# A change to a kernel

A Trainium2 kernel in raw Bass. Each change is traced through the code before it is run; then its result is given, and at the end why.

## The inputs

From the reference program:

~~~python
kernel_name = 'mk_xattn_seq_d2_seqx_r4_ddf4c1'
~~~

The reference program's inputs, by name, type and shape:

~~~text
x: float32 [4, 512, 256]
ctx_768: float32 [4, 1601, 192]
L0_xattn_Wq1: float32 [256, 1024]
L0_xattn_Wk1: float32 [256, 1024]
L0_xattn_Wv1: float32 [256, 1024]
L0_xattn_Wo1: float32 [1024, 256]
L0_xattn_bo1: float32 [256]
L0_xattn_Wq2: float32 [256, 1024]
L0_xattn_Wk2: float32 [192, 1024]
L0_xattn_Wv2: float32 [192, 1024]
L0_xattn_Wo2: float32 [1024, 256]
L0_xattn_bo2: float32 [256]
L0_xattn_Wp: float32 [256, 2048]
L0_xattn_bp: float32 [2048]
L0_xattn_Wf: float32 [1024, 256]
L0_xattn_bf: float32 [256]
L0_xattn_g1: float32 [256]
L0_xattn_b1: float32 [256]
L0_xattn_g2: float32 [256]
L0_xattn_b2: float32 [256]
L0_xattn_g3: float32 [256]
L0_xattn_b3: float32 [256]
L1_xattn_sq_w: float32 [256, 256]
L1_xattn_sk_w: float32 [256, 256]
L1_xattn_sv_w: float32 [256, 256]
L1_xattn_so_w: float32 [256, 256]
L1_xattn_so_b: float32 [256]
L1_xattn_cq_w: float32 [256, 256]
L1_xattn_ck_w: float32 [192, 256]
L1_xattn_cv_w: float32 [192, 256]
L1_xattn_co_w: float32 [256, 256]
L1_xattn_co_b: float32 [256]
L1_xattn_n1_g: float32 [256]
L1_xattn_n1_b: float32 [256]
L1_xattn_n2_g: float32 [256]
L1_xattn_n2_b: float32 [256]
L1_xattn_n3_g: float32 [256]
L1_xattn_n3_b: float32 [256]
L1_xattn_n4_g: float32 [256]
L1_xattn_n4_b: float32 [256]
L1_xattn_f1_w1: float32 [256, 1024]
L1_xattn_f1_b1: float32 [1024]
L1_xattn_f1_w2: float32 [1024, 256]
L1_xattn_f1_b2: float32 [256]
L1_xattn_f2_w1: float32 [256, 1024]
L1_xattn_f2_b1: float32 [1024]
L1_xattn_f2_w2: float32 [1024, 256]
L1_xattn_f2_b2: float32 [256]
~~~

## The kernel

This version passes the check below. Parts that the changes do not touch are left out, as marked.

~~~python
import math
from contextlib import ExitStack, suppress
from typing import Callable, NamedTuple
import concourse.bass as bass
from concourse import mybir
F32 = mybir.dt.float32
F32R = mybir.dt.float32r
ALU = mybir.AluOpType
ACT = mybir.ActivationFunctionType
AX = mybir.AxisListType
P = 128
B = 4
NQ = 512
# ... lines 14 to 26 left out
BANK = 512
class Attention:
    def __init__(self, name, layer, keys, cross):
        self.name, self.layer, self.keys, self.cross = name, layer, keys, cross
# ... lines 31 to 35 left out
        self.NG = B * self.groups_b
        self.kp = keys + keys % 2
        self.NC = -(-keys // P)
        self.NCP = -(-self.NC // 2)
# ... lines 40 to 47 left out
    def pair(self, cp):
        return [c for c in (2 * cp, 2 * cp + 1) if c < self.NC]
# ... lines 50 to 76 left out
class Program:
# ... lines 78 to 90 left out
        self.maxima = [dram(f"maxima{n}", [32, P], F32) for n in range(2)]
# ... lines 92 to 98 left out
    def sbuf(self, name, shape, dt):
        return self.keep.enter_context(self.nc.sbuf_tensor(name, shape, dt))
# ... lines 101 to 124 left out
    def vcol(self, name, t):
        at = VEC_AT[name] + t
# ... lines 127 to 166 left out
def wide_projection(pr, name, attn, x_in, after=None, x_out=None, fill=False, lead=None):
# ... lines 168 to 171 left out
    cross = a.cross
# ... lines 173 to 177 left out
    LAST = B - 1
# ... lines 179 to 203 left out
    d_tile, d_read, a_tile, a_read = sem("d_tile"), sem("d_read"), sem("a_tile"), sem("a_read")
    HALVES = [slice(0, NQ // 2), slice(NQ // 2, NQ)]
    centred, squared, inverted = sem("centred"), sem("squared"), sem("inverted")
# ... lines 207 to 211 left out
    with ExitStack() as st:
        def sb(what, shape, dt=F32):
            return st.enter_context(nc.sbuf_tensor(f"{name}_{what}", shape, dt))
        weights = []
        def weight(which, p, t, n):
            pair = [sb(f"{which}_{h}", [p, t, n], F32R) for h in ("hi", "lo")]
# ... lines 218 to 257 left out
        for which, hi, lo, p, t, n in weights:
# ... lines 259 to 267 left out
        if after:
# ... lines 269 to 280 left out
            steps += of(LAST, qs)
        else:
            steps = of(0, mean) + split(None, attn[3]) + of(0, var_) + split(attn[3], attn[5]) + of(0, scale + shift)
            def with_lead(b, part):
# ... lines 285 to 296 stand in the diff
                steps += with_lead(b, now[:3]) + of(b + 1, mean) + with_lead(b, now[3:7]) + of(b + 1, var_)
                steps += with_lead(b, now[7:14]) + of(b + 1, scale) + with_lead(b, now[14:18]) + of(b + 1, shift)
                steps += with_lead(b, now[18:])
        def takes_d(kind):
# ... lines 301 to 308 left out
        def d_bank(step):
            return ps[:, d_no[step] % ND, :]
# ... lines 311 to 318 left out
        block = lead.block if lead else st.enter_context(nc.Block())
# ... lines 320 to 336 left out
        def _(sp):
# ... lines 338 to 349 left out
            def store_split(step, scr, m, c0, w):
                n, b = split_no[step], step[2]
                sp.wait_ge(d_read, d_no[step] + 1)
# ... lines 353 to 366 left out
            for step in steps:
# ... lines 368 to 399 left out
                elif kind == "lead_kq":
# ... lines 401 to 408 left out
                    lead.load_kq(sp, m)
                elif kind == "lead_second":
                    lead.load_second(sp, m)
                elif kind == "lead_v":
# ... lines 413 to 415 left out
                    lead.load_v(sp, m)
                elif kind == "lead_store":
                    lead.store_maxima(sp, m)
                elif kind == "lead_load":
# ... lines 420 to 431 stand in the diff
                sp.wait_ge(*stored)
        @block.gpsimd
        def _(pool):
            pr.clear_old(pool)
            if lead:
                lead.pad(pool)
# ... lines 438 to 445 left out
            if lead:
                pool.wait_ge(fill_stored, 16)
                lead.minus(pool, 0, 4)
        @block.tensor
        def _(pe):
            def free_d(step):
                if d_no[step] >= ND:
                    pe.wait_ge(d_read, d_no[step] - ND + 1)
                return d_bank(step)
# ... lines 455 to 458 left out
            for step in steps:
# ... lines 460 to 487 left out
                elif kind == "max":
                    lead.maximum(pe, m, free_d(step)).then_inc(d_tile, 1)
# ... lines 490 to 518 left out
        def _(act):
            for step in steps:
                kind, m, b = step
                if kind == "piece":
                    act.wait_ge(w_raw[m], 16)
                    nc.scalar.copy(pieces[m][1], pieces[m][3]).then_inc(w_hi, 1)
# ... lines 525 to 528 left out
                elif kind == "scale":
                    for n, half in enumerate(HALVES):
                        act.wait_ge(inverted, 2 * b + n + 1)
# ... lines 532 to 545 left out
                elif kind == "context":
# ... lines 547 to 551 left out
                    nc.scalar.copy(c[0][:, m], ctx_raw[:, m]).then_inc(ctx_hi_done, 1)
                elif kind in ("q", "k"):
# ... lines 554 to 559 left out
                    nc.scalar.copy(sp_hi[:, n % SPL, 0:w], d_bank(step)[:, 0:w]).then_inc(hi_done, 1)
                elif kind == "v":
# ... lines 562 to 566 left out
                    nc.scalar.copy(v_sb[0:r, n % VPL, hf * vw:(hf + 1) * vw], a_bank(step)[0:r]).then_inc(a_read, 1)
        @block.vector
        def _(dve):
            for step in steps:
# ... lines 571 to 582 left out
                elif kind == "residual":
# ... lines 584 to 586 left out
                    for t in range(KT):
                        dve.wait_ge(d_tile, d_no["after", t, b] + 1)
                        nc.vector.scalar_tensor_tensor(out=xb[:, t, :], in0=d_bank(("after", t, b)),
# ... lines 590 to 592 left out
                    dve.sem_inc(d_read, KT)
                elif kind == "mean":
                    if b == 0 and after:
                        dve.wait_ge(w_split, split_by[after[1]])
                    stat = d_bank(step)
# ... lines 598 to 602 left out
                    dve.wait_ge(centred, 2 * b + 2)
                    dve.sem_inc(d_read, 1)
                elif kind == "var":
                    nc.vector.tensor_scalar(var[:], d_bank(step), EPS, None, ALU.add).then_inc(d_read, 1)
                    dve.wait_ge(d_read, d_no[step] + 1)
# ... lines 608 to 617 stand in the diff
                        for kt in range(KT):
                            last = nc.vector.scalar_tensor_tensor(
                                out=ud[:, kt, half], in0=xc[:, kt, half], scalar=pr.vcol(attn[1], kt),
                                in1=var[:, half], op0=ALU.mult, op1=ALU.mult)
# ... lines 622 to 634 left out
                elif kind in ("q", "k"):
                    n, w = split_no[step], NQ if kind == "q" else k_place(m)[2]
                    dve.wait_ge(hi_done, n + 1)
                    nc.vector.tensor_tensor(sp_lo[:, n % SPL, 0:w], d_bank(step)[:, 0:w],
                                            sp_hi[:, n % SPL, 0:w].bitcast(F32), ALU.subtract).then_inc(d_read, 1)
    d_last = {d_no[step] % ND: d_no[step] + 1 for step in sorted(d_no, key=d_no.get)}
    a_last = {a_no[step] % NA: a_no[step] + 1 for step in sorted(a_no, key=a_no.get)}
    return Drained([(d_read, d_last[n]) for n in range(ND)] + [(a_read, a_last[n]) for n in range(NA)],
# ... lines 643 to 664 left out
def narrow_regions(a):
# ... lines 666 to 668 left out
    late = dead + slot + tile_bytes([P, 4, 4, BANK])
# ... lines 670 to 673 left out
def feed_phase(pr, name, after, ff, attn=None, x_in=None, x_out=None, before=None):
# ... lines 675 to 678 left out
    cross = a is not None and a.cross
# ... lines 680 to 684 left out
    LAST = B - 1
# ... lines 686 to 724 left out
        return kind in ("after", "mean", "var", "q", "k", "out") or (kind == "gate" and geglu)
    def takes_a(kind):
        return kind in ("gate", "v")
# ... lines 728 to 733 left out
    EARLY = 0
# ... lines 735 to 749 left out
    d_tile, d_read, a_tile, a_read = sem("d_tile"), sem("d_read"), sem("a_tile"), sem("a_read")
    HALVES = [slice(0, NQ // 2), slice(NQ // 2, NQ)]
    x_summed, centred = sem("x_summed"), sem("centred")
    squared, inverted, rooted, scaled = sem("squared"), sem("inverted"), sem("rooted"), sem("scaled")
# ... lines 754 to 758 left out
    with ExitStack() as st:
        room_at, room_ends = narrow_regions(before) if before and not geglu else ({}, {})
        region_of = {what: region for region, tiles in FEED_PLACES.get(name, {}).items() for what in tiles}
        def put(what, shape, dt, at):
            with ExitStack() as below:
                if at:
                    below.enter_context(nc.sbuf_tensor(f"{name}_below_{what}", [P, at // 4], F32))
                return below.enter_context(nc.sbuf_tensor(f"{name}_{what}", shape, dt))
        def sb(what, shape, dt=F32):
            if not before:
                return st.enter_context(nc.sbuf_tensor(f"{name}_{what}", shape, dt))
            if geglu:
                starts[what] = 1024 * WP_AT[what]
                return put(what, shape, dt, starts[what])
            region = region_of.get(what, "top")
            at = room_at[region]
            room_at[region] += tile_bytes(shape)
            assert room_at[region] <= room_ends[region], (name, what, region)
            starts[what] = at
            return put(what, shape, dt, at)
        starts = {}
        weights = []
        def weight(which, p, t, n):
            pair = [sb(f"{which}_{h}", [p, t, n], F32R) for h in ("hi", "lo")]
# ... lines 783 to 826 left out
        if before:
            with nc.psum_tensor(f"{name}_ps", [P, ND + NA, BANK], F32) as ps:
# ... lines 829 to 834 left out
        for which, hi, lo, p, t, n in weights:
# ... lines 836 to 845 left out
        if before and geglu:
            EARLY = split_by[after[1]]
# ... lines 848 to 850 left out
        elif before:
            EARLY = split_by[attn[5]] if cross else len(pieces) - 1
# ... lines 853 to 901 left out
        def d_bank(step):
            return ps[:, d_no[step] % ND, :]
# ... lines 904 to 928 left out
        def load_second(sp):
            load_o(sp, 1)
# ... lines 931 to 937 left out
        def rest_of_piece(dve, m):
            dve.wait_ge(w_hi, m + 1)
            hi, lo, stacked = pieces[m][1], pieces[m][2], pieces[m][6]
            if stacked:
                nc.vector.tensor_tensor(hi[CREST:P], raw_piece(m)[CREST:P], hi[CREST:P].bitcast(F32),
                                        ALU.subtract).then_inc(w_split, 1)
            else:
                nc.vector.tensor_tensor(lo, raw_piece(m), hi.bitcast(F32), ALU.subtract).then_inc(w_split, 1)
# ... lines 946 to 958 left out
        if before:
            n_early = split_by[ff[3]] if geglu else EARLY
            early, late = range(n_early), range(n_early, EARLY)
# ... lines 962 to 1097 left out
                                last = nc.tensor.matmul(d_bank(("after", t, b)), wo[wi][:, kt, t * P:(t + 1) * P],
                                                        o[0][yi][:, kt], start=(kt + wi + yi == 0),
                                                        stop=(kt == ko - 1 and wi == 1))
# ... lines 1101 to 1256 left out
                        dve.wait_ge(d_tile, d_no["after", t, b] + 1)
                        nc.vector.scalar_tensor_tensor(out=xb[:, t, :], in0=d_bank(("after", t, b)),
                                                       scalar=pr.vcol(after[2], t), in1=x_from[:, t, :],
                                                       op0=ALU.add, op1=ALU.add).then_inc(x_summed, 1)
# ... lines 1261 to 1316 left out
def attend_narrow(pr, name, a, block, ahead):
    nc = pr.nc
    pr.join_phase()
    NC, KP, S, NB, NG = a.NC, a.kp, a.keys, a.NB, a.NG
    SLOTS = 3 if a.cross else 4
    RC = 4
    PAIRS = 2 * 4 * NB
    NI = 2 * PAIRS
    E = 4 * NC
    BANKS = 7
    LEAD = 4 if a.cross else 5
    OS = 3
    T = NG * NC
    HALF = NQ // 2
    LAST = a.chunk_rows(NC - 1)
    NV = 1 + (LAST < P)
    TURN_AT, INVERT_AT = NC + 2, NC + 4 if a.cross else NC + 3
    HIGH_AT = NC + 10 if a.cross else NC + 6
    def pairs_by(tau):
        return min(NG * PAIRS, -(-PAIRS * (NC + LEAD + tau + 1) // NC))
    def cut(tau):
        return (pairs_by(tau - 1) + pairs_by(tau) + 1) // 2
# ... lines 1339 to 1356 left out
    pad_set = sem("pad_set")
    item_done, item_read, max_done, turned = sem("item_done"), sem("item_read"), sem("max_done"), sem("turned")
    max_stored, row_loaded = ([sem(f"{what}{n}") for n in range(2)] for what in ("max_stored", "row_loaded"))
    st_done, exp_done, pv_done, pv_copied = sem("st_done"), sem("exp_done"), sem("pv_done"), sem("pv_copied")
    den_loaded, inv_loaded = ([sem(f"{what}{s}") for s in range(OS)] for what in ("den_loaded", "inv_loaded"))
    inverted, inv_stored, divided = sem("inverted"), sem("inv_stored"), sem("divided")
    sums_turned, inv_turned = sem("sums_turned"), sem("inv_turned")
# ... lines 1364 to 1368 left out
    with ExitStack() as st:
        def sb(what, shape, dt=F32):
            return st.enter_context(nc.sbuf_tensor(f"{name}_{what}", shape, dt))
# ... lines 1372 to 1380 left out
        sums = sb("sums", [P, NQ])
# ... lines 1382 to 1384 left out
        den = sb("den", [P, OS, 16])
        ring = st.enter_context(nc.psum_tensor(f"{name}_ring", [P, BANKS, BANK], F32))
        pv = st.enter_context(nc.psum_tensor(f"{name}_pv", [P, BANK], F32))
# ... lines 1388 to 1393 left out
        def _(sp):
            def load_kq(n):
                s = n % SLOTS
                if n >= SLOTS:
                    sp.wait_ge(st_done, (n - SLOTS + 1) * E)
                k_hi, k_lo = (t[n].rearrange("(j x) s -> x j s", j=2) for t in pr.k[a.name])
                q_hi, q_lo = (t[n].rearrange("(j x) s -> x j s", j=2) for t in pr.q[a.name])
                for part, (k_, q_) in enumerate(((k_hi, q_hi), (k_lo, q_hi), (k_hi, q_lo))):
                    sp.dma_start(words(kst[s][part:P:4]), k_).then_inc(loaded[s], 16)
                    sp.dma_start(words(qst[s][part:P:4]), q_).then_inc(loaded[s], 16)
# ... lines 1404 to 1406 left out
            def load_v(n):
                s, vs, full = n % SLOTS, v_of(n), NC - (LAST < P)
                if n >= SLOTS:
                    sp.wait_ge(pv_done, 2 * (n - SLOTS + 1) * NC)
                sp.dma_start(v[s][:, 0:full, :], vs[:, 0:full, :]).then_inc(v_loaded[s], 16)
                if full < NC:
                    sp.dma_start(v[s][0:LAST, full:NC, :], vs[0:LAST, full:NC, :]).then_inc(v_loaded[s], 16)
            def store_maxima(n):
                sp.wait_ge(turned, n + 1)
                if n >= 2:
                    sp.wait_ge(row_loaded[n % 2], 16 * (n // 2))
                sp.dma_start(pr.maxima[n % 2].rearrange("c (b i) -> b c i", b=4), row_turned[:, n % 2, :])\
                    .then_inc(max_stored[n % 2], 16)
            def load_maxima(n):
                sp.wait_ge(max_stored[n % 2], 16 * (n // 2 + 1))
                sp.dma_start(words(qst[n % SLOTS][63:P:64]),
                             pr.maxima[n % 2][0:16].rearrange("(r j t) i -> r j (t i)", r=2, j=2))\
                    .then_inc(row_loaded[n % 2], 16)
# ... lines 1425 to 1430 left out
            def store_inverses(n):
                if by_turns(n):
                    return
                sp.wait_ge(inverted, n + 1)
# ... lines 1435 to 1438 left out
            def load_inverses(n):
# ... lines 1440 to 1442 left out
                if n >= OS:
                    sp.wait_ge(divided, n - OS + 1)
                rows = pr.inverse[n % 2][0:16].rearrange("(h u c) i -> h u (c i)", h=4, u=1)
                sp.dma_start(inv[:, n % OS, :], rows.to_broadcast([4, 32, NQ])).then_inc(inv_loaded[n % OS], 16)
            def store(n):
# ... lines 1448 to 1453 left out
            def at(step, n):
                if 0 <= n < NG:
                    step(n)
# ... lines 1457 to 1495 left out
        def _(pool):
            pr.clear_old(pool)
            nc.gpsimd.memset(row_max[:], 0.0).then_inc(pad_set, 1)
            def divide(i):
                pool.wait_ge(pv_copied, i + 1)
# ... lines 1501 to 1504 left out
                nc.gpsimd.tensor_tensor(o_full[:, i % OS, :], o_full[:, i % OS, :], inv[:, i % OS, :], ALU.mult)\
                    .then_inc(divided, 1)
            def low_part(i):
# ... lines 1508 to 1514 left out
        def _(pe):
            def bank_free(n):
                if n >= BANKS:
                    of_maxima, m = users[n - BANKS]
                    pe.wait_ge(item_read if of_maxima else exp_done, m + 1)
            def maxima(p0, p1):
                for g in range(2 * p0, 2 * p1):
                    i, j, t, nb, r = item_of(g)
                    if g % NI == 0:
                        pe.wait_ge(loaded[i % SLOTS], 16 * 6 * (i // SLOTS + 1))
                        if i < SLOTS:
                            pe.wait_ge(filled[i], 32)
                    n = item_place(g)
                    bank_free(n)
                    rows, at = slice(64 * r, 64 * r + 63), a.block_at[nb]
                    nc.tensor.matmul(ring[:, n % BANKS, 0:a.blk], qst[i % SLOTS][rows, j, t * P:(t + 1) * P],
                                     kst[i % SLOTS][rows, j, at:at + a.blk], start=True, stop=True)\
                        .then_inc(item_done, 1)
            def scores(i, ch, j):
                if ch == 0 and j == 0:
                    pe.wait_ge(row_loaded[i % 2], 16 * (i // 2 + 1))
                keys = a.chunk_rows(ch)
                for r in range(2):
                    e = i * E + 4 * ch + 2 * j + r
                    n = score_place(e)
                    bank_free(n)
                    rows = slice(64 * r, 64 * r + 64)
                    nc.tensor.matmul(ring[0:keys, n % BANKS, :], kst[i % SLOTS][rows, j, ch * P:ch * P + keys],
                                     qst[i % SLOTS][rows, j, :], start=True, stop=True).then_inc(st_done, 1)
            def values(tau, half):
# ... lines 1545 to 1550 left out
                if ch == 0 and half == 0:
                    pe.wait_ge(v_loaded[i % SLOTS], 16 * NV * (i // SLOTS + 1))
                    if i:
                        pe.wait_ge(pv_copied, i)
# ... lines 1555 to 1577 left out
        def _(act):
# ... lines 1579 to 1582 left out
            def raw_copy(i):
                act.wait_ge(pv_done, 2 * (i + 1) * NC)
                if i >= OS:
                    act.wait_ge(o_lo_done, i - OS + 1)
                nc.scalar.copy(o_full[:, i % OS, :], pv[:]).then_inc(pv_copied, 1)
            def high_part(i):
                if i < NG - 1:
                    act.wait_ge(divided, i + 1)
                else:
                    act.wait_ge(last_divided, 1)
                if i >= OS:
                    act.wait_ge(o_stored[i % OS], 32 * (i // OS))
                nc.scalar.copy(o_hi[:, i % OS, :], o_full[:, i % OS, :]).then_inc(o_hi_done, 1)
# ... lines 1596 to 1599 left out
            for tau in range(T):
# ... lines 1601 to 1605 left out
                if tau >= RC:
                    act.wait_ge(pv_done, 2 * (tau - RC + 1))
# ... lines 1608 to 1617 left out
        def _(dve):
            def turn(i):
                dve.wait_ge(item_read, (i + 1) * NI)
                if NB > 1:
                    nc.vector.reduce_max(row_max[:, i % 2, 0:16], blk_max[:, i % 2], AX.X).then_inc(max_done, 1)
                    dve.wait_ge(max_done, i + 1)
                if i >= 2:
                    dve.wait_ge(max_stored[i % 2], 16 * (i // 2))
                nc.vector.transpose(row_turned[:, i % 2, :], row_max[:, i % 2, :]).then_inc(turned, 1)
            def turn_sums(i):
                dve.wait_ge(pv_copied, i + 1)
                nc.vector.transpose(sums[:], o_full[:, i % OS, :]).then_inc(sums_turned, 1)
            def invert_turned(i):
                n = 1 if a.cross else i + 1
                dve.wait_ge(sums_turned, n)
                if a.cross:
                    dve.wait_ge(inv_stored, 16 * (NG - 1))
                nc.vector.reciprocal(den[:, i % OS, :], sums[:].rearrange("p (k i) -> p k i", i=32)[:, :, 16])\
                    .then_inc(inverted, 1)
                dve.wait_ge(inverted, i + 1)
                if i >= OS:
                    dve.wait_ge(divided, i - OS + 1)
                cols = den[:, i % OS, :].rearrange("p (k o) -> p k o", o=1)
                nc.vector.transpose(inv[:, i % OS, :], cols.to_broadcast([P, 16, 32])).then_inc(inv_turned, 1)
            def invert(i):
                dve.wait_ge(den_loaded[i % OS], 16 * (i // OS + 1))
                nc.vector.reciprocal(den[:, i % OS, :], den[:, i % OS, :]).then_inc(inverted, 1)
            def blocks(g0, g1):
                for g in range(g0, g1):
                    i, j, t, nb, r = item_of(g)
                    c = 8 * r + 4 * j + t
                    dst = blk_max[:, i % 2, c, nb:nb + 1] if NB > 1 else row_max[:, i % 2, c:c + 1]
                    dve.wait_ge(item_done, g + 1)
                    nc.vector.reduce_max(dst, ring[:, item_place(g) % BANKS, 0:a.blk], AX.X).then_inc(item_read, 1)
                    if g % NI == NI - 1:
                        turn(i)
            dve.wait_ge(pad_set, 1)
# ... lines 1655 to 1678 left out
    return End((item_read, NG * NI), {3: (pv_copied, NG)}, stored_by)
def attend_then_feed(pr, attend, names, a, **feed):
    stage = feed_phase(pr, names[1], before=a, **feed)
    block, ahead = next(stage)
    end = attend(pr, names[0], a, block, ahead)
    with suppress(StopIteration):
        stage.send(end)
def project_then_attend(pr, names, a, **projection):
    stage = wide_stage(pr, names[1], a)
    drained = wide_projection(pr, names[0], lead=next(stage), **projection)
    with suppress(StopIteration):
        stage.send(drained)
        next(stage)
def attend_wide(pr, name, a, block, ahead):
    stage = wide_stage(pr, name, a, block, ahead)
# ... lines 1694 to 1696 left out
    return end
def wide_stage(pr, name, a, block=None, ahead=None):
    nc = pr.nc
    if ahead:
# ... lines 1701 to 1736 stand in the diff
    users = bank_order()
    place = {block: n for n, block in enumerate(users)}
    def score_bank(e):
        return place[False, e] % BANKS
    def max_bank(g):
        return place[True, g] % BANKS
# ... lines 1743 to 1747 left out
    minus_set, pad_set = sem("minus_set"), sem("pad_set")
    item_done, item_read, max_done, turned = sem("item_done"), sem("item_read"), sem("max_done"), sem("turned")
    max_stored, row_loaded = ([sem(f"{what}{n}") for n in range(2)] for what in ("max_stored", "row_loaded"))
    st_done, exp_done, pv_done, pv_copied = sem("st_done"), sem("exp_done"), sem("pv_done"), sem("pv_copied")
    pool_sum, dve_sum, merged, den_done = sem("pool_sum"), sem("dve_sum"), sem("merged"), sem("den_done")
    sums_turned, inverted, inv_turned = sem("sums_turned"), sem("inverted"), sem("inv_turned")
    divided, o_hi_done, o_lo_done = sem("divided"), sem("o_hi_done"), sem("o_lo_done")
# ... lines 1755 to 1757 left out
    with ExitStack() as st:
        def sb(what, shape, dt=F32):
            return st.enter_context(nc.sbuf_tensor(f"{name}_{what}", shape, dt))
# ... lines 1761 to 1767 left out
        if LEADS:
            for s in (0, 1, 3):
                slot(s)
            with nc.sbuf_tensor(f"{name}_fill_rows", [32, 2, CROSS1.kp], F32) as fill_room:
# ... lines 1772 to 1775 left out
        def load_kq(sp, n):
            s = n % SLOTS
            if n >= SLOTS:
                sp.wait_ge(st_done, (n - SLOTS + 1) * E)
            (k_hi, k_lo), q_hi = (t[n] for t in pr.k[a.name]), pr.q[a.name][0][n]
            for h in range(2):
                for half, part in enumerate((k_hi, k_lo) if h == 0 else (k_lo, k_hi)):
                    sp.dma_start(words(kst[s][64 * half:64 * half + 64, h]), part[64 * h:64 * h + 64])\
                        .then_inc(loaded[s], 16)
            for half in range(2):
                sp.dma_start(words(qst[s][64 * half:64 * half + 64]), q_hi.rearrange("(h r) s -> r h s", h=2))\
                    .then_inc(loaded[s], 16)
        def load_second(sp, n):
            s, k_hi, q_lo = n % SLOTS, pr.k[a.name][0][n], pr.q[a.name][1][n]
            for dst, src in ((k2[s], k_hi), (q2[s], q_lo)):
                sp.dma_start(words(dst[0:64]), src.rearrange("(h r) s -> r h s", h=2)).then_inc(loaded2[s], 16)
        def load_v(sp, n):
            columns = slice(n % a.groups_b * P, (n % a.groups_b + 1) * P)
            vs = pr.v[a.name][n // a.groups_b][:, :, columns]
            s, full = n % SLOTS, NC - (LAST < P)
            if n >= SLOTS:
                sp.wait_ge(pv_done, (n - SLOTS + 1) * NC)
            sp.dma_start(v[s][:, 0:full, :], vs[:, 0:full, :]).then_inc(v_loaded[s], 16)
            if full < NC:
                sp.dma_start(v[s][0:LAST, full:NC, :], vs[0:LAST, full:NC, :]).then_inc(v_loaded[s], 16)
        def store_maxima(engine, n):
            engine.wait_ge(turned, n + 1)
            if n >= 2:
                engine.wait_ge(row_loaded[n % 2], 16 * (n // 2))
            engine.dma_start(pr.maxima[n % 2].rearrange("c (b i) -> b c i", b=4), row_turned[:, n % 2, :])\
                .then_inc(max_stored[n % 2], 16)
        def load_maxima(engine, n):
            engine.wait_ge(max_stored[n % 2], 16 * (n // 2 + 1))
            engine.dma_start(words(q2[n % SLOTS][64:65]), pr.maxima[n % 2][0:8].rearrange("(o h t) i -> o h (t i)", o=1, h=2))\
                .then_inc(row_loaded[n % 2], 16)
        def pad(pool):
            nc.gpsimd.memset(row_max[:], 0.0).then_inc(pad_set, 1)
            pool.wait_ge(pad_set, 1)
# ... lines 1814 to 1817 left out
        def pair_of(p):
            i, m = divmod(p, PAIRS)
            return i, m // NB, m % NB
        def maximum(pe, g, bank):
            i, t, nb = pair_of(g // 2)
            if g % (2 * PAIRS) == 0:
                pe.wait_ge(loaded[i % SLOTS], 16 * 6 * (i // SLOTS + 1))
            h, at = g % 2, a.block_at[nb]
# ... lines 1826 to 1839 stand in the diff
        drained = None
        if not LEADS:
            for s in (n % SLOTS for n in range(NG - SLOTS, NG)):
                slot(s)
        else:
            drained = yield Lead(block, range(BASE), fill_room, pad, minus, load_kq, load_second, load_v,
                                 store_maxima, load_maxima, maximum, reduce, transpose_row)
        prob = sb("prob", [P, RC, 2, 2, BANK])
        prob_sum = sb("prob_sum", [P, 2, 2, BANK])
        CS = 1 if a.cross else 2
        chunk_sum = sb("chunk_sum", [P, CS, 2, NQ])
        blk_max = sb("blk_max", [P, 2, 8, NB]) if NB > 1 else None
# ... lines 1852 to 1859 stand in the diff
        sums = st.enter_context(nc.psum_tensor(f"{name}_sums", [P, BANK], F32))
        pv = st.enter_context(nc.psum_tensor(f"{name}_pv", [P, BANK], F32))
        def prob_of(w, h):
            return prob[:, w % RC, h]
        @block.sync
        def _(sp):
            def store(sp, n):
# ... lines 1867 to 1869 left out
            def at(step, n):
                if 0 <= n < NG:
                    step(sp, n)
            if ahead:
                load_kq(sp, 0)
                load_second(sp, 0)
                load_kq(sp, 1)
                load_v(sp, 0)
                store_maxima(sp, 0)
                load_maxima(sp, 0)
# ... lines 1880 to 1885 stand in the diff
            for i in range(NG + 3):
                if ahead and i == NG - 1:
                    groups_done(NG - 1)
                    for stored in stored_by(a.groups_b):
                        sp.wait_ge(*stored)
                    ahead.load_first(sp)
                elif ahead and i == NG:
# ... lines 1893 to 1895 left out
                    ahead.load_second(sp)
                if a.cross:
                    at(load_kq, i + SLOTS - 1)
                    at(load_second, i + SLOTS - 1)
# ... lines 1900 to 1910 stand in the diff
                    sp.wait_ge(*stored)
        @block.gpsimd
        def _(pool):
            if ahead:
# ... lines 1915 to 1917 left out
            else:
                for stored in drained.stored:
                    pool.wait_ge(*stored)
                minus(pool, SLOTS - 1, SLOTS)
            def add(i, m):
                cp, h = pool_sums[m]
                pool.wait_ge(exp_done, step_of(i, cp, 1, h) + 1)
                if cp == 1:
                    if i:
                        pool.wait_ge(merged, 2 * i if dve_sums else (i - 1) * 2 + h + 1)
                    other = prob_of(i * NCP, h)
# ... lines 1929 to 1931 left out
                nc.gpsimd.tensor_tensor(prob_sum[:, h], prob_of(i * NCP + cp, h), other, ALU.add)\
# ... lines 1933 to 1944 left out
        def denominators(pe, i):
            pe.wait_ge(merged, 2 * (i + 1))
            if i:
                pe.wait_ge(o_lo_done, i)
            for h in range(2):
                last = nc.tensor.matmul(sums[64 * h:64 * h + 64, :], pr.ones[:, 0:64],
                                        chunk_sum[:, i % CS, h, :], start=True, stop=True)
            last.then_inc(den_done, 1)
        @block.tensor
        def _(pe):
            def bank_free(block):
                n = place[block]
                if n >= BANKS:
                    of_maxima, m = users[n - BANKS]
                    pe.wait_ge(item_read if of_maxima else exp_done, m + 1 - (BASE if of_maxima else 0))
                elif drained:
                    pe.wait_ge(*drained.banks_read[n])
            def maxima(p0, p1):
                for g in range(2 * p0, 2 * p1):
                    bank_free((True, g))
                    maximum(pe, g, ring[:, max_bank(g)]).then_inc(item_done, 1)
            def scores(w, k, h):
                i, cp = divmod(w, NCP)
                s, ch, e = i % SLOTS, 2 * cp + k, step_of(i, cp, k, h)
                if cp == 0 and k == 0 and h == 0:
                    pe.wait_ge(loaded2[s], 32 * (i // SLOTS + 1))
                    pe.wait_ge(row_loaded[i % 2], 16 * (i // 2 + 1))
                    if drained and i < SLOTS:
# ... lines 1973 to 1977 left out
                out = ring[0:keys, score_bank(e), :]
# ... lines 1979 to 1981 left out
            def values(w):
                i, cp = divmod(w, NCP)
                for ch in a.pair(cp):
                    if ch == 0:
                        pe.wait_ge(v_loaded[i % SLOTS], 16 * NV * (i // SLOTS + 1))
                        if i:
                            pe.wait_ge(pv_copied, i)
                        elif drained:
                            for read in drained.banks_read[BANKS:]:
                                pe.wait_ge(*read)
                    pe.wait_ge(exp_done, step_of(i, cp, ch % 2, 1) + 1)
                    keys = a.chunk_rows(ch)
                    for h in range(2):
# ... lines 1995 to 2025 stand in the diff
                    act.wait_ge(o_stored[i % OS], 32 * (i // OS))
                nc.scalar.copy(o_hi[:, i % OS, :], sums[:]).then_inc(o_hi_done, 1)
            def prob_free(w, h):
                i, cp = divmod(w, NCP)
                act.wait_ge(pv_done, i * NC + min(NC, 2 * cp + 2))
                one = (max(cp, 1), h)
                if one in pool_sums:
                    act.wait_ge(pool_sum, i * len(pool_sums) + pool_sums.index(one) + 1)
                else:
# ... lines 2035 to 2052 stand in the diff
                            prob_free(w - RC, h)
                        e = step_of(i, cp, ch % 2, h)
# ... lines 2055 to 2065 stand in the diff
                dve.wait_ge(item_read, 2 * (i + 1) * PAIRS - BASE)
                if NB > 1:
                    nc.vector.reduce_max(row_max[:, i % 2, 0:8], blk_max[:, i % 2], AX.X).then_inc(max_done, 1)
                    dve.wait_ge(max_done, i + 1)
                transpose_row(dve, i)
# ... lines 2071 to 2085 stand in the diff
                    .then_inc(inv_turned, 1)
            def last_sum(i):
                cp = NCP - 1
                rows = a.chunk_rows(2 * cp)
                dve.wait_ge(exp_done, step_of(i, cp, 0, 1) + 1)
                dve.wait_ge(pool_sum, (i + 1) * len(pool_sums))
                nc.vector.tensor_tensor(prob_sum[0:rows, :, 0, :], prob_sum[0:rows, :, 0, :],
                                        prob[0:rows, (i * NCP + cp) % RC, :, 0, :], ALU.add).then_inc(dve_sum, 1)
# ... lines 2094 to 2136 stand in the diff
    pr.end_join()
    yield End((item_read, 2 * NG * PAIRS), {2: (o_lo_done, NG), 3: (pv_copied, NG)}, stored_by, lambda pe: denominators(pe, NG - 1))
def build(nc, ins, out):
    with ExitStack() as keep:
        pr = Program(nc, ins, out, keep)
# ... lines 2142 to 2190 left out
~~~

## The check

Each version is built for the chip and then run in the instruction-level simulator with its race detector on. The run must end, and the outputs must be finite and agree with the reference within bounds. A version can fail by a data race, a semaphore race, a deadlock, NaN or inf, wrong values, a read of memory that it has not written, or a refusal by the build. The simulator fills memory that was never written with NaN and refuses most reads of bytes that still belong to an earlier tile.

## Change 1, to the kernel above

~~~diff
--- before.py
+++ after.py
@@ -285,12 +285,15 @@
                 out = []
                 for kind, m in part:
                     if kind == "v" and b == LAST:
-                        out += [("max", n) for n in lead.items[2 * m:2 * m + 2]]
+                        out += [("max", n) for n in lead.items[8 + 2 * m:10 + 2 * m]]
+                    elif kind == "v" and b == LAST - 1 and m % 2 == 0:
+                        out += [("max", n) for n in lead.items[m:m + 2]]
                     out.append((kind, m))
-                    out += {("v", 1, 1): [("lead_kq", 0)], ("v", 4, 1): [("lead_second", 0)], ("v", 6, 1): [("lead_v", 0)],
-                            ("v", 1, 2): [("lead_kq", 1)], ("v", 4, 2): [("lead_second", 1)], ("v", 6, 2): [("lead_v", 1)],
-                            ("v", 0, 3): [("lead_kq", 2)], ("v", 5, 3): [("lead_store", 0)],
-                            ("v", 7, 3): [("lead_load", 0)]}.get((kind, m, b), [])
+                    out += {("v", 0, 1): [("lead_kq", 0)], ("v", 3, 1): [("lead_second", 0)], ("v", 6, 1): [("lead_v", 0)],
+                            ("v", 0, 2): [("lead_kq", 1)], ("v", 3, 2): [("lead_second", 1)], ("v", 5, 2): [("lead_v", 1)],
+                            ("v", 7, 2): [("lead_store", 0), ("lead_kq", 2)],
+                            ("v", 1, 3): [("lead_load", 0)], ("v", 4, 3): [("lead_store", 1)],
+                            ("v", 6, 3): [("lead_load", 1)]}.get((kind, m, b), [])
                 return of(b, out)
             for b in range(B):
                 now = qs + kvs
@@ -420,12 +423,10 @@
                     lead.load_maxima(sp, m)
             if lead:
                 lead.load_kq(sp, 3)
-                lead.store_maxima(sp, 1)
+                lead.store_maxima(sp, 2)
                 lead.load_second(sp, 2)
+                lead.load_maxima(sp, 2)
                 lead.load_v(sp, 2)
-                lead.load_maxima(sp, 1)
-                lead.load_second(sp, 3)
-                lead.load_v(sp, 3)
             if x_out is not None:
                 sp.wait_ge(x_stored[0], 16 * B)
             for stored in splits_stored(len(split_no)) + v_rows_stored(B * a.NC):
@@ -608,10 +609,10 @@
                     for half in HALVES:
                         nc.vector.reciprocal(var[:, half], var[:, half]).then_inc(inverted, 1)
                 elif kind == "max":
-                    lead.reduce(m, d_bank(step)).then_inc(d_read, 1)
-                    if (m + 1) % (len(lead.items) // 2) == 0:
+                    lead.reduce(dve, m, d_bank(step)).then_inc(d_read, 1)
+                    if m % 8 == 7:
                         dve.wait_ge(d_read, d_no[step] + 1)
-                        lead.turn(dve, m // (len(lead.items) // 2))
+                        lead.turn(dve, m // 8)
                 elif kind == "scale":
                     for n, half in enumerate(HALVES):
                         dve.wait_ge(rooted, 2 * b + n + 1)
@@ -1701,36 +1702,42 @@
         pr.join_phase()
     else:
         pr.start_phase()
-    LEADS = 0 if ahead else 2
+    LEADS = 0 if ahead else 3
     NC, NCP, KP, S, NB, NG = a.NC, a.NCP, a.kp, a.keys, a.NB, a.NG
     SLOTS = 3 if a.cross else 5
-    RC = 3 if a.cross else 4
-    OS = 3 if a.cross else 4
+    RC = 4
+    OS = 2 if a.cross else 4
+    RB = 1 if a.cross else 2
     PAIRS = 4 * NB
     NI = 2 * PAIRS
     E = 2 * NC
     BANKS = 6
-    LEAD = 3
     T = NG * NCP
     LAST = a.chunk_rows(NC - 1)
     NV = 1 + (LAST < P)
-    DEN_AT = NCP + 2
-    HIGH_AT = DEN_AT + (3 if a.cross else 1)
-    SUM_AT, MERGE_AT = 2 * NCP + 1, 2 * NCP + 3
-    TURN_AT, INVERT_AT, DIVIDE_AT, LOW_AT = (2 * DEN_AT + n for n in ((1, 3, 5, 7) if a.cross else (0, 1, 1, 3)))
     pool_sums = [(cp, h) for cp in range(1, min(NCP, 6)) for h in range(2)]
     dve_sums = [(cp, h) for cp in range(6, NCP) for h in range(2)]
-    def pairs_by(w):
-        return min(NG * PAIRS, -(-PAIRS * (NCP + min(LEAD, w + 1 + LEADS) + w + 1) // NCP))
+    stints = [[0], [1, 2], [3, 4], [5, 6]] if a.cross else [[0, 1]]
+    NM = len(stints)
+    NS = NG * NM
+    def units(k):
+        return [k // NM * NCP + cp for cp in stints[k % NM]]
+    def pairs_by(k):
+        ahead_by, ramp = ((10, 14, 18, 22), 6) if a.cross else ((10,), 10)
+        steady = PAIRS * (k // NM + 1) + ahead_by[k % NM]
+        if LEADS:
+            return min(NG * PAIRS, max(steady, LEADS * PAIRS))
+        return min(NG * PAIRS, steady, PAIRS + ramp * (k + 1))
     BASE = 2 * pairs_by(-1) if LEADS else 0
-    def cut(w):
-        return max(pairs_by(w - 1), pairs_by(w) - 2) if a.cross else pairs_by(w)
+    def cut(k):
+        return min(pairs_by(k), pairs_by(k - 1) + 2)
     def bank_order():
         blocks = [(True, g) for g in range(BASE, 2 * pairs_by(-1))]
-        for w in range(T):
-            i, cp = divmod(w, NCP)
-            blocks += [(False, step_of(i, cp, ch % 2, h)) for ch in a.pair(cp) for h in range(2)]
-            blocks += [(True, g) for g in range(2 * pairs_by(w - 1), 2 * pairs_by(w))]
+        for k in range(NS):
+            for w in units(k):
+                i, cp = divmod(w, NCP)
+                blocks += [(False, step_of(i, cp, ch % 2, h)) for ch in a.pair(cp) for h in range(2)]
+            blocks += [(True, g) for g in range(2 * pairs_by(k - 1), 2 * pairs_by(k))]
         return blocks
     def step_of(i, cp, k, h):
         return i * E + 4 * cp + 2 * k + h
@@ -1826,14 +1833,14 @@
             half = slice(64 * h, 64 * h + 64)
             return nc.tensor.matmul(bank[:, 0:a.blk], qst[i % SLOTS][half, h, t * P:(t + 1) * P],
                                     kst[i % SLOTS][half, h, at:at + a.blk], start=True, stop=True)
-        def reduce(g, bank):
+        def reduce(dve, g, bank):
+            if g == 0:
+                dve.wait_ge(pad_set, 1)
             i, t, nb = pair_of(g // 2)
             c = 4 * (g % 2) + t
             dst = blk_max[:, i % 2, c, nb:nb + 1] if NB > 1 else row_max[:, i % 2, c:c + 1]
             return nc.vector.reduce_max(dst, bank[:, 0:a.blk], AX.X)
         def transpose_row(dve, i):
-            if i == 0:
-                dve.wait_ge(pad_set, 1)
             if i >= 2:
                 dve.wait_ge(max_stored[i % 2], 16 * (i // 2))
             nc.vector.transpose(row_turned[:, i % 2, :], row_max[:, i % 2, :]).then_inc(turned, 1)
@@ -1852,8 +1859,9 @@
         if not LEADS:
             row_max, row_turned = rows()
         o_hi, o_lo = sb("o_hi", [P, OS, NQ], F32R), sb("o_lo", [P, OS, NQ], F32R)
-        den, inv_cols = sb("den", [P, NQ]), sb("inv_cols", [P, 16])
-        o_raw = sb("o_raw", [P, 2, NQ])
+        den = chunk_sum[:, 0, 0, :] if a.cross else sb("den", [P, NQ])[:]
+        inv_cols = sb("inv_cols", [P, 16])
+        o_raw = sb("o_raw", [P, RB, NQ])
         if LEADS:
             slot(SLOTS - 1)
         ring = st.enter_context(nc.psum_tensor(f"{name}_ring", [P, BANKS, BANK], F32))
@@ -1880,6 +1888,11 @@
                 load_second(sp, 1)
                 load_v(sp, 1)
                 ahead.load_early(sp)
+            else:
+                load_kq(sp, 4)
+                for n in range(3, SLOTS):
+                    load_second(sp, n)
+                    load_v(sp, n)
             def groups_done(n):
                 sp.wait_ge(st_done, n * E)
                 sp.wait_ge(pv_done, n * NC)
@@ -1900,11 +1913,12 @@
                     at(load_v, i + SLOTS - 1)
                     at(store_maxima, i + 1)
                     at(load_maxima, i + 1)
-                    at(store, i - 1)
+                    at(store, i - 2)
                 else:
-                    at(load_kq, i + SLOTS - 1)
-                    at(load_second, i + SLOTS - 1)
-                    at(load_v, i + SLOTS - 1)
+                    if i:
+                        at(load_kq, i + SLOTS - 1)
+                        at(load_second, i + SLOTS - 1)
+                        at(load_v, i + SLOTS - 1)
                     at(store, i - 3)
             if not ahead:
                 for stored in stored_by(NG):
@@ -1995,31 +2009,35 @@
                         last = nc.tensor.matmul(pv[64 * h:64 * h + 64, :], v[i % SLOTS][0:keys, ch, 64 * h:64 * h + 64],
                                                 prob_of(w, h)[0:keys, ch % 2, :], start=(ch == 0), stop=(ch == NC - 1))
                     last.then_inc(pv_done, 1)
-            def sums_at(w):
-                if w >= DEN_AT and (w - DEN_AT) % NCP == 0 and (w - DEN_AT) // NCP < NG:
-                    denominators(pe, (w - DEN_AT) // NCP)
+            def sums_at(k):
+                if a.cross and k >= 5 and k % NM == 1:
+                    denominators(pe, (k - 5) // NM)
+                elif not a.cross and k:
+                    denominators(pe, k - 1)
             if not drained:
                 maxima(0, pairs_by(-1))
-            for w in range(T):
-                for ch in a.pair(w % NCP):
-                    for h in range(2):
-                        scores(w, ch % 2, h)
-                maxima(pairs_by(w - 1), cut(w))
-                if w:
-                    values(w - 1)
-                sums_at(w)
-                maxima(cut(w), pairs_by(w))
-            values(T - 1)
-            if not ahead:
-                for w in range(T, T + DEN_AT):
-                    sums_at(w)
+            for k in range(NS):
+                for w in units(k):
+                    for ch in a.pair(w % NCP):
+                        for h in range(2):
+                            scores(w, ch % 2, h)
+                maxima(pairs_by(k - 1), cut(k))
+                if k:
+                    for w in units(k - 1):
+                        values(w)
+                sums_at(k)
+                maxima(cut(k), pairs_by(k))
+            for w in units(NS - 1):
+                values(w)
+            if not a.cross:
+                sums_at(NS)
         @block.scalar
         def _(act):
             def raw_copy(i):
                 act.wait_ge(pv_done, (i + 1) * NC)
-                if i >= 2:
-                    act.wait_ge(divided, i - 1)
-                nc.scalar.copy(o_raw[:, i % 2, :], pv[:]).then_inc(pv_copied, 1)
+                if i >= RB:
+                    act.wait_ge(divided, i - RB + 1)
+                nc.scalar.copy(o_raw[:, i % RB, :], pv[:]).then_inc(pv_copied, 1)
             def high_part(i):
                 act.wait_ge(divided, i + 1)
                 if i >= OS:
@@ -2035,18 +2053,16 @@
                     act.wait_ge(dve_sum, i + 1)
             for w in range(T):
                 i, cp = divmod(w, NCP)
-                if cp == 1 and i:
+                if a.cross and cp == 1 and i:
                     raw_copy(i - 1)
+                elif not a.cross and cp == 0 and i >= 2:
+                    raw_copy(i - 2)
                 if ahead and w - NCP in ahead.early:
                     ahead.round_piece(act, w - NCP)
                 elif ahead and w == T - 2:
                     for m in ahead.late:
                         ahead.round_piece(act, m)
-                if not a.cross and cp == NCP - 1 and LEADS <= i + 1 < NG:
-                    load_maxima(act, i + 1)
                 for ch in a.pair(cp):
-                    if ch == a.pair(cp)[-1] and w >= HIGH_AT and (w - HIGH_AT) % NCP == 0:
-                        high_part((w - HIGH_AT) // NCP)
                     keys = a.chunk_rows(ch)
                     for h in range(2):
                         if w >= RC and ch % 2 == 0:
@@ -2055,11 +2071,19 @@
                         act.wait_ge(st_done, e + 1)
                         nc.scalar.activation(prob_of(w, h)[0:keys, ch % 2, :], ring[0:keys, score_bank(e), :],
                                              ACT.Exp, scale=a.scale).then_inc(exp_done, 1)
-                if not a.cross and cp == NCP - 2 and LEADS <= i + 1 < NG:
-                    store_maxima(act, i + 1)
+                if cp == 4 and i:
+                    high_part(i - 1)
+                elif cp == NCP - 1 and not a.cross and i >= 2:
+                    high_part(i - 2)
+                if not a.cross and cp == 0 and LEADS <= i + 1 < NG:
+                    load_maxima(act, i + 1)
+                elif not a.cross and cp == 1 and LEADS <= i + 2 < NG:
+                    store_maxima(act, i + 2)
+            if not a.cross:
+                raw_copy(NG - 2)
+                high_part(NG - 2)
             raw_copy(NG - 1)
-            for i in range((T - 1 - HIGH_AT) // NCP + 1, NG):
-                high_part(i)
+            high_part(NG - 1)
         @block.vector
         def _(dve):
             def turn(i):
@@ -2071,15 +2095,15 @@
             def blocks(p0, p1):
                 for g in range(2 * p0, 2 * p1):
                     dve.wait_ge(item_done, g + 1 - BASE)
-                    reduce(g, ring[:, max_bank(g)]).then_inc(item_read, 1)
+                    reduce(dve, g, ring[:, max_bank(g)]).then_inc(item_read, 1)
                     if g % NI == NI - 1:
                         turn(g // NI)
             def turn_sums(i):
                 dve.wait_ge(den_done, i + 1)
-                nc.vector.transpose(den[:], sums[:]).then_inc(sums_turned, 1)
+                nc.vector.transpose(den, sums[:]).then_inc(sums_turned, 1)
             def invert(i):
                 dve.wait_ge(sums_turned, i + 1)
-                nc.vector.reciprocal(inv_cols[:], den[:].rearrange("p (k i) -> p k i", i=32)[:, :, 0])\
+                nc.vector.reciprocal(inv_cols[:], den.rearrange("p (k i) -> p k i", i=32)[:, :, 0])\
                     .then_inc(inverted, 1)
                 dve.wait_ge(inverted, i + 1)
                 nc.vector.transpose(sums[:], inv_cols[:].rearrange("p (k o) -> p k o", o=1).to_broadcast([P, 16, 32]))\
@@ -2094,43 +2118,57 @@
             def last_merge(i):
                 if i >= CS:
                     dve.wait_ge(den_done, i - CS + 1)
+                    dve.wait_ge(inverted, i)
                 dve.wait_ge(dve_sum, i + 1)
                 nc.vector.tensor_tensor(chunk_sum[:, i % CS], prob_sum[:, :, 0, :], prob_sum[:, :, 1, :], ALU.add)\
                     .then_inc(merged, 2)
             def divide(i):
                 dve.wait_ge(pv_copied, i + 1)
                 dve.wait_ge(inv_turned, i + 1)
-                nc.vector.tensor_tensor(sums[:], o_raw[:, i % 2, :], sums[:], ALU.mult).then_inc(divided, 1)
+                nc.vector.tensor_tensor(sums[:], o_raw[:, i % RB, :], sums[:], ALU.mult).then_inc(divided, 1)
             def low_part(i):
                 dve.wait_ge(o_hi_done, i + 1)
                 if i >= OS:
                     dve.wait_ge(o_stored[i % OS], 32 * (i // OS))
                 nc.vector.tensor_tensor(o_lo[:, i % OS, :], sums[:], o_hi[:, i % OS, :].bitcast(F32), ALU.subtract)\
                     .then_inc(o_lo_done, 1)
-            def late(step, half, at):
-                if half >= at and (half - at) % (2 * NCP) == 0 and (half - at) // (2 * NCP) < NG:
-                    step((half - at) // (2 * NCP))
-            if not drained:
-                dve.wait_ge(pad_set, 1)
-                blocks(0, pairs_by(-1))
-            for half in range(2 * (T + HIGH_AT + 1)):
-                w = half // 2
-                if ahead and half % 2 and w - NCP in ahead.early:
-                    ahead.rest_of_piece(dve, w - NCP)
-                elif ahead and half == 2 * T - 1:
+            def at(step, i):
+                if 0 <= i < NG:
+                    step(i)
+            def behind_scores(k):
+                if not a.cross:
+                    at(low_part, k - 2)
+                elif k % NM == 2:
+                    at(invert, k // NM - 1)
+                    at(divide, k // NM - 1)
+            def behind_values(k):
+                if not a.cross:
+                    at(turn_sums, k - 1)
+                    at(invert, k - 1)
+                    at(divide, k - 1)
+                elif k % NM == 0:
+                    at(last_sum, k // NM - 1)
+                    at(last_merge, k // NM - 1)
+                elif k % NM == 1:
+                    at(turn_sums, k // NM - 1)
+                elif k % NM == 2:
+                    at(low_part, k // NM - 1)
+                if ahead and k < NS:
+                    for m in ahead.early:
+                        if m + NCP in units(k):
+                            ahead.rest_of_piece(dve, m)
+                if ahead and k == NS - 1:
                     for m in ahead.late:
                         ahead.rest_of_piece(dve, m)
-                if half % 2 == 0:
-                    blocks(pairs_by(w - 1), cut(w))
-                else:
-                    blocks(cut(w), pairs_by(w))
-                late(turn_sums, half, TURN_AT)
-                if dve_sums:
-                    late(last_sum, half, SUM_AT)
-                    late(last_merge, half, MERGE_AT)
-                late(invert, half, INVERT_AT)
-                late(divide, half, DIVIDE_AT)
-                late(low_part, half, LOW_AT)
+            if not drained:
+                blocks(0, pairs_by(-1))
+            for k in range(NS + NM + (0 if a.cross else 1)):
+                if k < NS:
+                    blocks(pairs_by(k - 1), cut(k))
+                behind_scores(k)
+                if k < NS:
+                    blocks(cut(k), pairs_by(k))
+                behind_values(k)
     if not ahead:
         yield None
         return
~~~

### Trace

1. Hunks in diff order.
- Lead list: `max` items spread over batches 2 and 3; `lead_*` steps moved; a second store/load pair.
- SP tail: store/load of maxima 2; seconds and v of slot 3 removed.
- DVE `max`: `reduce(dve, ...)`, turn every 8 items.
- `wide_stage` constants: LEADS 3, cross RC 4, OS 2, RB 1; `stints`, `units`, new `pairs_by`, `cut`, `bank_order`.
- `reduce` takes the `pad_set` wait from `transpose_row`.
- `den` aliases `chunk_sum` for cross; `o_raw` has RB slots.
- SP: `load_kq(4)` and the seconds/v of 3 and 4 before the loop; cross `store` at i-2.
- PE, ACT and DVE loops rescheduled by stint.

2. Which attention leads? The lead side uses 5 slots and pairs with `not ahead`, so it is the self one; NB must be 1 there, since `blk_max` is created only after the yield. The old formula with 16 items (2 for each of 8 v steps) fits NCP=2, PAIRS=4. The stints fit cross NCP=7 and self NCP=2.

3. Item count. Self `pairs_by(-1)`: k//NM = -1, steady = 0+10, max(10, 12) = 12, BASE = 24. The list takes `items[m:m+2]` for m=0,2,4,6 (0..7), then `items[8+2*m:10+2*m]` for m=0..7 (8..23). All 24 occur once, in order, and `m % 8 == 7` turns groups 0, 1, 2.

4. Lead order. Group 0's kq is issued at (v,0,1), its maxima in batch 2. `lead_store 0` follows v 7 of batch 2, after item 7. Group 1's items 8..15 are listed before v 3 of batch 3, its store after v 4; group 2's kq is issued at (v,7,2), its items begin at v 4 of batch 3. SP, PE, ACT and DVE each walk one list, and in it none of these steps waits on a later one. The waits at lines 401 to 415 are left out.

5. Two-deep buffers at group 2. `transpose_row(2)` waits `max_stored[0]` ≥ 16 (store 0). `store_maxima(2)` waits `turned` ≥ 3 and `row_loaded[0]` ≥ 16, so `maxima[0]` has been read. `load_maxima(2)` waits `max_stored[0]` ≥ 32. Each semaphore has one DMA in flight at a time, so no partial counts mix. These close.

6. `pad_set`. The wait now precedes g=0's write of `row_max`, an improvement in order. The drained stage starts at g=24, after it on the same queue. Cross starts with `blocks(0, ...)`, so `reduce` at g=0 waits too.

7. Slots 3 and 4. `load_kq(3)` stays in the projection; `load_second(3)` and `load_v(3)` come once, from `range(3, SLOTS)`. `if i:` removes i=0, which would have loaded 4 again. Loads for n=5.. wait `st_done` and `pv_done`. Counts on `loaded`, `loaded2` and `v_loaded` stay one set per slot turn.

8. Self maxima stores in ACT. Store 3 falls at i=1, cp 1; load 3 at i=2, cp 0; scores of group 3 need it. General: store k+2 in group k needs `turned` k+3, or 4k+12 pairs. `cut(k)` = min(4k+14, 4k+10+2) = 4k+12, done by DVE before anything that waits on ACT. This holds exactly, with no slack, and the last stores are bounded by `< NG`.

9. Self output chain at middle k. DVE `divide(k-1)` in step k needs `raw_copy(k-1)`, which ACT runs at the start of group k+1. ACT first finishes group k: `high_part(k-2)` needs `divided` k-1, given in DVE step k-1; `store_maxima(k+2)` is met by step 8. `raw_copy(k-1)` needs `pv_done` k*NC, from PE's `values` in step k, which need `pv_copied` k-1, copied at the start of group k. PE `denominators(k-1)` needs `o_lo_done` k-1, from `low_part(k-2)` in `behind_scores(k)`, itself met by ACT's exps of k, whose scores PE has issued. No cycle.

10. Self tail. DVE runs k to NG+1, reaching `low_part(NG-1)`. ACT ends with `raw_copy(NG-2)`, `high_part(NG-2)`, `raw_copy(NG-1)`, `high_part(NG-1)`. `sums_at(NS)` gives `denominators(NG-1)`. All groups get every step once.

11. Banks: a stint of two units makes up to 8 scores over 6 banks. Score n waits for n-6, at worst an exp of the same stint. Can that exp be held? Cross with RC=4: cp 1 needs values of the prior cp 4, cp 2 of cp 5 (PE at k%4=0), cp 3 of cp 6 plus `dve_sum` (DVE at k%4=0), cp 4 of this group's cp 0 (k%4=1), cp 5 and 6 of cp 1 and 2 (k%4=2). Each is in an earlier PE step than the score. Closed.

12. Cross pair order, if NB=4 (the key count is left out): ahead 10, 14, 18, 22 on PAIRS=16; start 16, then 22, 28, 34, 38, 42: rising. The next group's maxima end in k%4=2, before its scores. `load_kq(i+2)` at SP iteration i needs only `st_done` i*E, so group i+2's first pairs at k%4=2 have their operands.

13. Cross chain. `raw_copy(i)` at cp 1 of the next group needs values [5,6], run at k%4=0, and `divided` i. `values` of [0] at k%4=1 waits that copy. `denominators` runs for k = 5, 9, ..., 4NG-3, groups 0..NG-2; the last is the End closure. `divide` at k%4=2 gets `pv_copied`; `high_part` at cp 4 feeds `low_part` in the same stint. DVE runs to NS+3, covering the last group.

14. `o_hi` with two slots. `high_part(i)` needs the store of i-2, issued at SP iteration i. Its last predecessors there are `turned` i+2 and `load_maxima(i+1)`, already required by group i+1's scores, during which `high_part(i)` runs. At i=NG-1 `groups_done(NG-1)` comes first, also met. No hang from OS=2.

15. Does `den` in `chunk_sum[:, 0, 0, :]` clobber? `turn_sums` waits `den_done`, on the second matmul; the Trainium skill's TensorE page says matmuls complete in program order, so both halves were read. The next `last_merge` waits `inverted` i, after the reciprocal read `den`. `invert` waits `sums_turned` before it reads. On `sums`, PE waits `o_lo_done`; ACT and DVE alternate through `divided` and `o_hi_done`. VectorE may write fp32 PSUM, and each divide has one PSUM input, as the Trainium skill's PSUM page requires.

16. Space. Cross: `prob` grows 8 KiB; `o_hi`/`o_lo` shrink 4, `den` 2, `o_raw` 2. The sum is zero, so the end address holds; self sizes are unchanged. Inside, `prob_sum`, `chunk_sum` and `o_hi` move up 8 KiB, `o_lo` 6 KiB, while the feed tiles stay at `WP_AT`. Bytes formerly `den` now belong to `o_lo`, read by stores at the end. The gates of those feed tiles are left out, so this stays open.

17. Early pieces: `round_piece` runs at w = m+NCP in ACT, `rest_of_piece` at the stint holding that w. Late: ACT at T-2, DVE at NS-1, the same stint. No cycle.

18. No fault follows from the printed lines. The riskiest new access is `turn_sums` writing `den` over `chunk_sum`, closed by `den_done` and `dve.wait_ge(inverted, i)`; the unseen residue is the shifted cross layout beneath the feed tiles, which would show as a data race. The forecast is a pass.

Verdict before the run: it passes the check (chance of passing: 66 in 100).

### Result

The version passed the check. It also gave the right result on a Trainium2 chip.

## Why change 1 passed

A near version failed with a data race:

~~~text
RaceCondition: Single-core race (core 0)
WRITE(a0_row_max) without proper synchronization with prior op WRITE(a0_row_max) which is Pool instruction #12, but this WRITE is only synchronized with Pool instructions through #11.
Prior Instruction I-392 :  PL Memset out=[dt.float32@a0_row_max_set:[[64, 128], [1, 64]]] mode=Const constant=0  update:S[a0_pad_set]++1
Current Instruction I-1915 : DVE TensorReduce wait:S[p0_d_tile]>=50 out=[dt.float32@a0_row_max_set:[[64, 128], [1, 1]]] in=[dt.float32@p0_ps_set+512:[[4096, 128], [1, 512]]] op=AluOpType.max axis=AxisListType.X  update:S[p0_d_read]++1
~~~

From that version to this one:

~~~diff
--- before.py
+++ after.py
@@ -610,5 +610,5 @@
                         nc.vector.reciprocal(var[:, half], var[:, half]).then_inc(inverted, 1)
                 elif kind == "max":
-                    lead.reduce(m, d_bank(step)).then_inc(d_read, 1)
+                    lead.reduce(dve, m, d_bank(step)).then_inc(d_read, 1)
                     if m % 8 == 7:
                         dve.wait_ge(d_read, d_no[step] + 1)
@@ -1834,5 +1834,7 @@
             return nc.tensor.matmul(bank[:, 0:a.blk], qst[i % SLOTS][half, h, t * P:(t + 1) * P],
                                     kst[i % SLOTS][half, h, at:at + a.blk], start=True, stop=True)
-        def reduce(g, bank):
+        def reduce(dve, g, bank):
+            if g == 0:
+                dve.wait_ge(pad_set, 1)
             i, t, nb = pair_of(g // 2)
             c = 4 * (g % 2) + t
@@ -1840,6 +1842,4 @@
             return nc.vector.reduce_max(dst, bank[:, 0:a.blk], AX.X)
         def transpose_row(dve, i):
-            if i == 0:
-                dve.wait_ge(pad_set, 1)
             if i >= 2:
                 dve.wait_ge(max_stored[i % 2], 16 * (i // 2))
@@ -2096,5 +2096,5 @@
                 for g in range(2 * p0, 2 * p1):
                     dve.wait_ge(item_done, g + 1 - BASE)
-                    reduce(g, ring[:, max_bank(g)]).then_inc(item_read, 1)
+                    reduce(dve, g, ring[:, max_bank(g)]).then_inc(item_read, 1)
                     if g % NI == NI - 1:
                         turn(g // NI)
@@ -2162,5 +2162,4 @@
                         ahead.rest_of_piece(dve, m)
             if not drained:
-                dve.wait_ge(pad_set, 1)
                 blocks(0, pairs_by(-1))
             for k in range(NS + NM + (0 if a.cross else 1)):
~~~

The easiest place to break is the first write of `row_max` in the lead. Hunk 1 moves the first `max` items from batch 3 to batch 2. `pad` clears the whole buffer on Pool with `nc.gpsimd.memset(row_max[:], 0.0).then_inc(pad_set, 1)`. The reduction of item 0 writes column 0 on VectorE. A memset that lands late would erase that maximum.

In this version `reduce` runs `if g == 0: dve.wait_ge(pad_set, 1)` before its write. Every later reduction, and the drained stage from item 24, comes after that wait on the same queue. The cross attention also starts at g=0, so its removed wait before `blocks(0, pairs_by(-1))` is replaced.

The near version lacked only this: there the wait stood in `transpose_row`, reached after eight items. Its message names I-392, the Memset that increments `a0_pad_set`, and I-1915, a TensorReduce into the first column that waits only `p0_d_tile`. The DVE had been ordered only through Pool instruction #11, and the memset is #12.

The kernel before the change also waited in `transpose_row`; its first item came in batch 3, so a left-out wait likely ordered it by then. The rule comes from the message; the Trainium skill agrees that engines synchronize only through semaphores.

The trace in hindsight. Step 6 decided it: it saw that the `pad_set` wait now precedes g=0's write. The final step instead ranked `den` over `chunk_sum` as the riskiest access; that closure is also sound.

One step is false. Step 8 says the cut is "done by DVE before anything that waits on ACT". From k=3 the turn inside that cut waits `max_stored` of store k, which ACT issues in group k-2. That is earlier, so there is no cycle, and 4k+12 stands.

Step 4 left open the waits in left-out lines, step 12 assumed NB=4, and step 16 left the feed tiles' gates open. The pass settles that none of them breaks this version; it does not confirm NB=4.

To carry over. When a change moves an engine's first write to a buffer earlier, check that the wait on another engine's initial clear stands before that first write, not only before the later read.
